# A change to a kernel

A Trainium2 kernel in raw Bass. Each change is traced through the code before it is run; then its result is given, and at the end why.

## The inputs

From the reference program:

~~~python
kernel_name = 'mk_adj_resnorm_d1_adj_512_ba9077'
_drawn_inputs = setup_inputs
def setup_inputs(seed: int = 0):
    np.random.seed(seed)
    _w = jnp.asarray
    def _rec_inputs():
        import jax
        import jax.numpy as jnp
        _gk = jax.random.key(seed)
        x = 7.22e-05 + 1 * jax.random.normal(jax.random.fold_in(_gk, 1), (128, 64, 512), jnp.float32)
        _a = jax.random.bernoulli(jax.random.fold_in(_gk, 2), 0.125, (64, 64))
        _a = jnp.logical_or(_a, jnp.swapaxes(_a, -1, -2))
        _a = jnp.logical_or(_a, jnp.eye(64, dtype=bool))
        adj = _a.astype(jnp.int32)
        return x, adj
    x, adj = _rec_inputs()
    def _L0_gnn_setup():
        import jax, jax.numpy as jnp
        import numpy as np
        LEAKY_ALPHA = 0.01
        NEG_INF = -1000000000.0
        LN_EPS = 1e-05
        def _gat_heads(x, adj, W, a):
            O = W.shape[-1]
            Wh = jnp.einsum('bnf,hfo->bhno', x, W)
            f1 = jnp.einsum('bhno,ho->bhn', Wh, a[:, :O])
            f2 = jnp.einsum('bhno,ho->bhn', Wh, a[:, O:])
            e = f1[:, :, :, None] + f2[:, :, None, :]
            e = jnp.where(e > 0, e, LEAKY_ALPHA * e)
            e = jnp.where(adj[None, None] > 0, e, NEG_INF)
            attn = jax.nn.softmax(e, axis=-1)
            return jnp.einsum('bhnm,bhmo->bhno', attn, Wh)
        key = jax.random.key(seed)
        ks = jax.random.split(key, 10)
        B, N, F_in, F_hid, H, F_out, D_ff = (8, 2048, 512, 512, 4, 512, 512)
        s = 0.05
        return {'enc_inputs': jax.random.normal(ks[0], (B, N, F_in), jnp.float32), 'adj': jax.random.randint(ks[1], (N, N), 0, 2, jnp.int32), 'W_heads': jax.random.normal(ks[2], (H, F_in, F_hid), jnp.float32) * s, 'a_heads': jax.random.normal(ks[3], (H, 2 * F_hid), jnp.float32) * s, 'W_out': jax.random.normal(ks[4], (H * F_hid, F_out), jnp.float32) * s, 'a_out': jax.random.normal(ks[5], (2 * F_out,), jnp.float32) * s, 'w1': jax.random.normal(ks[6], (F_out, D_ff), jnp.float32) * s, 'b1': jnp.zeros((D_ff,), jnp.float32), 'w2': jax.random.normal(ks[7], (D_ff, F_out), jnp.float32) * s, 'b2': jnp.zeros((F_out,), jnp.float32), 'ln_gamma': jnp.ones((F_out,), jnp.float32), 'ln_beta': jnp.zeros((F_out,), jnp.float32)}
    _L0_gnn_all = _L0_gnn_setup()
    _L0_gnn_in = {k: v for k, v in _L0_gnn_all.items() if k in ('W_heads', 'a_heads', 'W_out', 'a_out', 'w1', 'b1', 'w2', 'b2', 'ln_gamma', 'ln_beta', )}
    del _L0_gnn_all
    return {
        "x": x,
        "adj": adj,
        "L0_gnn_W_heads": _L0_gnn_in["W_heads"],
        "L0_gnn_a_heads": _L0_gnn_in["a_heads"],
        "L0_gnn_W_out": _L0_gnn_in["W_out"],
        "L0_gnn_a_out": _L0_gnn_in["a_out"],
        "L0_gnn_w1": _L0_gnn_in["w1"],
        "L0_gnn_b1": _L0_gnn_in["b1"],
        "L0_gnn_w2": _L0_gnn_in["w2"],
        "L0_gnn_b2": _L0_gnn_in["b2"],
        "L0_gnn_ln_gamma": _L0_gnn_in["ln_gamma"],
        "L0_gnn_ln_beta": _L0_gnn_in["ln_beta"],
    }
def setup_inputs(seed=0):
    import zlib
    import numpy as np
    out = dict(_drawn_inputs(seed))
    spreads = {'L0_gnn_b1': (0.0, 0.1),
     'L0_gnn_b2': (0.0, 0.1),
     'L0_gnn_ln_gamma': (1.0, 0.2),
     'L0_gnn_ln_beta': (0.0, 0.1)}
    factors = {}
    for name, (base, spread) in spreads.items():
        noise = np.random.default_rng([zlib.crc32(name.encode()), seed]).standard_normal(out[name].shape)
        drawn = base * np.exp(spread * noise) if base else spread * noise
        out[name] = jnp.asarray(drawn.astype(out[name].dtype))
    for name, factor in factors.items():
        out[name] = (out[name] * factor).astype(out[name].dtype)
    return out
~~~

## The kernel

This version passes the check below. Parts that the changes do not touch are left out, as marked.

~~~python
from contextlib import ExitStack
import numpy as np
def build(nc, x, x_t, adj, w_heads, a_heads, w_out, a_out, w1, b1, w2, b2, gamma, beta, mid, out):
    layers_block(nc, x, x_t, adj, w_heads, a_heads, w_out, a_out, mid)
    ffn_block(nc, x, w1, b1, w2, b2, gamma, beta, mid, out)
def layers_block(nc, x, x_t, adj, w_heads, a_heads, w_out, a_out, mid):
    import concourse.bass as bass
    from concourse import mybir
    F32, F32R = mybir.dt.float32, mybir.dt.float32r
    ALU, ACT = mybir.AluOpType, mybir.ActivationFunctionType
    AX = mybir.AxisListType.X
    P = 128
    N = adj.shape[0]
    NH, F, O = w_heads.shape
    FT = F // P
    OT = O // P
    CB = 4
    CP = CB // 2
    T = CB * N
    CHUNKS = x.shape[0] // T
    TILES = NH * OT
    GQ = FT * CP
    LAG = 3
# ... lines 24 to 27 left out
    with ExitStack() as ctx:
        def sb(name, shape, dt=F32):
            return ctx.enter_context(nc.sbuf_tensor(name, shape, dt))
        def sem(name):
            return ctx.enter_context(nc.semaphore(name))
        wh_hi = sb("wh_hi", [P, NH, FT, O], F32R)
        wh_lo = sb("wh_lo", [P, NH, FT, O], F32R)
        wo_hi = sb("wo_hi", [P, TILES, O], F32R)
        wo_lo = sb("wo_lo", [P, TILES, O], F32R)
        u = sb("u", [P, FT, 2 * NH])
        a_row = sb("a_row", [P, 2, O])
        x_dup = sb("x_dup", [P, F])
# ... lines 40 to 45 left out
        h_full = sb("h_full", [P, 2, T])
        h_hi = sb("h_hi", [P, RING, T], F32R)
        h_lo = sb("h_lo", [P, RING, T], F32R)
        logits = sb("logits", [P, CP, 2 * NH])
# ... lines 50 to 56 left out
        o_buf = sb("o_buf", [P, O])
# ... lines 58 to 67 left out
        limit = sb("limit", [P, N])
        def bank(name):
            return ctx.enter_context(nc.psum_tensor(name, [P, 512], F32))
# ... lines 71 to 80 stand in the diff
            sem("diag_done"), sem("spread_ps"), sem("scores_done"), sem("exps_done"))
        attn_done, attn_t_ps, attn_t_hi_done, attn_t_lo_done = (
            sem("attn_done"), sem("attn_t_ps"), sem("attn_t_hi_done"), sem("attn_t_lo_done"))
        front_step = sem("front_step")
        g_ps, g_hi_done, g_lo_done = sem("g_ps"), sem("g_hi_done"), sem("g_lo_done")
        h_ps_done, h_exp, h_min, h_elu, h_hi_done, h_lo_done, t_done = (
            sem("h_ps_done"), sem("h_exp"), sem("h_min"), sem("h_elu"), sem("h_hi_done"), sem("h_lo_done"),
            sem("t_done"))
        logits2_done, diag2_done, spread2_ps, scores2_done, exps2_done, attn2_done = (
            sem("logits2_done"), sem("diag2_done"), sem("spread2_ps"), sem("scores2_done"), sem("exps2_done"),
            sem("attn2_done"))
        attn2_t_ps, attn2_t_hi_done, attn2_t_lo_done = (
            sem("attn2_t_ps"), sem("attn2_t_hi_done"), sem("attn2_t_lo_done"))
        t_hi_done, t_lo_done, o_ps, o_exp, o_min, o_elu = (
            sem("t_hi_done"), sem("t_lo_done"), sem("o_ps"), sem("o_exp"), sem("o_min"), sem("o_elu"))
        tail_step = sem("tail_step")
        block = ctx.enter_context(nc.Block())
# ... lines 98 to 108 stand in the diff
                eng.wait_ge(what, count)
        def chunks(eng, iteration):
            iteration(0, 0, first=True, last=False)
            iteration(1, 1, first=False, last=False)
            with eng.Fori(1, CHUNKS // 2 - 1, 1) as i:
                iteration(i * 2, 0, first=False, last=False)
                iteration(i * 2 + 1, 1, first=False, last=False)
            iteration(CHUNKS - 2, 0, first=False, last=False)
            iteration(CHUNKS - 1, 1, first=False, last=True)
        @block.sync
        def _(sp):
# ... lines 120 to 139 stand in the diff
                    sp.dma_start(x_dup[half * N:(half + 1) * N, :],
                                 x[bass.ts(c * CB + b, N), :]).then_inc(x_in, 16)
            def load_x_t(c, p):
                if p == 0:
                    after(sp, attn_t_ps, c * CP)
                sp.dma_start(attn_flat[:, p * F:(p + 1) * F], x_t[bass.ts(c * CP + p, P), :])\
                    .then_inc(x_t_in, 16)
# ... lines 147 to 151 left out
            def tail(c):
                for p in range(CP):
                    sp.wait_ge(o_elu, c * CP + p + 1)
                    sp.dma_start(mid[bass.ts(c * CP + p, P), :], o_buf[:, :]).then_inc(mid_out, 16)
# ... lines 156 to 162 stand in the diff
            tail(CHUNKS - 1)
            sp.wait_ge(mid_out, 16 * CP * CHUNKS)
# ... lines 165 to 183 stand in the diff
                    pe.wait_ge(attn_done, c + 1)
                else:
                    pe.wait_ge(attn_t_lo_done, c * CP + p)
                for h in range(NH):
                    twice = attn[:, p, h, :, :].rearrange("p d n -> p (d n)")
                    last = transpose(x_ps[0][:, h * P:(h + 1) * P], twice, ident[:, :])
                last.then_inc(attn_t_ps, 1)
            def gather(c, q):
                ft, p = q // CP, q % CP
# ... lines 193 to 204 stand in the diff
                last.then_inc(g_ps, 1)
            def head(c, v):
# ... lines 207 to 223 stand in the diff
                    hh, hl = (s[:, v % RING, p * P:(p + 1) * P] for s in (h_hi, h_lo))
                    to = t_ps[par][p][:, :]
                    mm(to, hh, wo_hi[:, v, :], start=v == 0, stop=False)
                    mm(to, hh, wo_lo[:, v, :], start=False, stop=False)
                    last = mm(to, hl, wo_hi[:, v, :], start=False, stop=v == TILES - 1)
                last.then_inc(t_done, 1)
            def spread2(c, in_loop):
                pe.wait_ge(diag2_done, c + 1)
                if in_loop:
                    pe.wait_ge(g_lo_done, (c + 2) * GQ)
# ... lines 234 to 242 left out
            def attend2(c, p):
# ... lines 244 to 248 left out
                to = x_ps[1][:, :]
                mm(to, attn2_t_hi[:, p, :], t_hi[:, :], start=True, stop=False)
                mm(to, attn2_t_hi[:, p, :], t_lo[:, :], start=False, stop=False)
# ... lines 252 to 292 stand in the diff
            spread2(CHUNKS - 1, False)
            transpose_attn2(CHUNKS - 1)
            attend2(CHUNKS - 1, 0)
            attend2(CHUNKS - 1, 1)
        @block.scalar
        def _(act):
            copy, exp = ACT.Copy, ACT.Exp
            def g_round(c, q):
                ft, p = q // CP, q % CP
                if q == 0:
# ... lines 303 to 309 stand in the diff
                if b == 0:
                    after(act, g_ps, c * GQ)
                act.activation(x_split[:, b, :], x_dup[:, :], copy).then_inc(x_hi_done, 1)
# ... lines 313 to 328 left out
            def t_round(c, par, p):
# ... lines 330 to 332 left out
                act.activation(t_hi[:, :], t_ps[par][p][:, :], copy).then_inc(t_hi_done, 1)
            def out_exp(c, p):
# ... lines 335 to 337 left out
                act.activation(o_buf[:, :], x_ps[1][:, :], exp).then_inc(o_exp, 1)
            def iteration(c, par, first, last):
                for q in range(GQ):
                    g_round(c, q)
                for v in range(TILES):
# ... lines 343 to 374 stand in the diff
            attn_t_round(0, 0)
            attn_t_round(0, 1)
            chunks(act, iteration)
            c, par = CHUNKS - 1, (CHUNKS - 1) % 2
# ... lines 379 to 382 left out
            t_round(c, par, 1)
            out_exp(c, 1)
# ... lines 385 to 397 stand in the diff
                tt(attn[:, :, :, 0, :], spread_view, f1, ALU.add).then_inc(front_step, 1)
                dve.wait_ge(front_step, base + 1)
                stt(sc, sc, ALPHA, sc, ALU.mult, ALU.max).then_inc(front_step, 1)
                dve.wait_ge(front_step, base + 2)
                tt(sc, sc, limit[:, :].unsqueeze(1).to_broadcast([P, CP * NH, N]), ALU.min)\
                    .then_inc(front_step, 1)
                dve.wait_ge(front_step, base + 3)
                nc.vector.tensor_reduce(row_max[:, :], sc, AX, ALU.max).then_inc(front_step, 1)
                dve.wait_ge(front_step, base + 4)
                tt(sc, sc, row_max[:, :].unsqueeze(2).to_broadcast([P, CP * NH, N]), ALU.subtract)\
                    .then_inc(scores_done, 1)
            def normalise(c):
                base = c * 6 + 4
# ... lines 411 to 413 left out
                nc.vector.reciprocal(row_inv[:, :], row_sum[:, :]).then_inc(front_step, 1)
                dve.wait_ge(front_step, base + 2)
                inv = row_inv[:, :].unsqueeze(2).to_broadcast([P, CP * NH, N])
                tt(attn_copy, scores_g, inv, ALU.mult)
                tt(scores_g, scores_g, inv, ALU.mult).then_inc(attn_done, 1)
            def attn_t_rest(c, p):
                dve.wait_ge(attn_t_hi_done, c * CP + p + 1)
                hi, lo = (s[:, p, :, :].rearrange("p h n -> p (h n)") for s in (attn_t_hi, attn_t_lo))
                tt(lo, x_ps[0][:, :], hi.bitcast(F32), ALU.subtract).then_inc(attn_t_lo_done, 1)
            def g_rest(c, q):
                ft, p = q // CP, q % CP
# ... lines 425 to 431 stand in the diff
                dve.wait_ge(a_row_in, 16 * (NH + 1))
                after(dve, mid_out, c * CP * 16)
                after(dve, diag2_done, c)
                base = c * (2 * CP - 1 + 6)
                for k in range(2 * CP):
                    p, j = k // 2, k % 2
                    done, by = (logits2_done, 1) if k == 2 * CP - 1 else (tail_step, 1)
                    if k:
                        dve.wait_ge(tail_step, base + k)
# ... lines 441 to 443 left out
            def scores2(c):
                base = c * (2 * CP - 1 + 6) + 2 * CP - 1
# ... lines 446 to 459 left out
            def normalise2(c):
                base = c * (2 * CP - 1 + 6) + 2 * CP - 1 + 4
# ... lines 462 to 471 left out
            def attn2_t_rest(c):
                dve.wait_ge(attn2_t_hi_done, c + 1)
                hi, lo = (s[:, :, :].rearrange("p a n -> p (a n)") for s in (attn2_t_hi, attn2_t_lo))
# ... lines 475 to 479 left out
            def out_elu(c, p):
                dve.wait_ge(o_exp, c * CP + p + 1)
                ts(o_buf[:, :], o_buf[:, :], 1.0, -1.0, ALU.min, ALU.add).then_inc(o_min, 1)
                dve.wait_ge(o_min, c * CP + p + 1)
                tt(o_buf[:, :], x_ps[1][:, :], o_buf[:, :], ALU.max).then_inc(o_elu, 1)
            def iteration(c, par, first, last):
                for q in range(GQ):
                    g_rest(c, q)
                if not first:
                    logits2_of(c - 1, 1 - par)
                for v in range(TILES):
                    dve.wait_ge(h_exp, c * TILES + v + 1)
                    full = h_full[:, v % 2, :]
# ... lines 493 to 523 stand in the diff
            dve.wait_ge(limit_done, 1)
# ... lines 525 to 545 stand in the diff
            attn_t_rest(0, 1)
            chunks(dve, iteration)
            c, par = CHUNKS - 1, (CHUNKS - 1) % 2
# ... lines 549 to 557 left out
        def _(pool):
            tt = nc.gpsimd.tensor_tensor
            def x_rest(c, b):
                n = c * CB + b
                pool.wait_ge(x_hi_done, n + 1)
                rest = x_split[N:P, b, :]
# ... lines 564 to 571 stand in the diff
                last.then_inc(diag_done, 1)
            def diagonal2(c):
                pool.wait_ge(logits2_done, c + 1)
                after(pool, attn2_done, c)
                tt(attn2[:, :, :], logits2[:, 1, :].unsqueeze(2).to_broadcast([P, CP, N]),
                   node_ident[:, :].unsqueeze(1).to_broadcast([P, CP, N]), ALU.mult).then_inc(diag2_done, 1)
            def iteration(c, par, first, last):
                if not first:
                    diagonal2(c - 1)
                for v in range(TILES):
                    pool.wait_ge(h_hi_done, c * TILES + v + 1)
                    tt(h_lo[:, v % RING, :], h_full[:, v % 2, :], h_hi[:, v % RING, :].bitcast(F32),
                       ALU.subtract).then_inc(h_lo_done, 1)
                    if not last:
# ... lines 586 to 592 stand in the diff
            pool.wait_ge(const_step, 2)
            nc.gpsimd.memset(same_batch[0:N, 0:N], 1.0).then_inc(const_step, 1)
# ... lines 595 to 597 left out
            nc.gpsimd.affine_select(out=ident[:, :], in_=ident[:, :], compare_op=ALU.not_equal, fill=1.0,
                                    base=0, pattern=[[-1, P]], channel_multiplier=1)\
                .then_inc(const_step, 1)
# ... lines 601 to 606 stand in the diff
            chunks(pool, iteration)
            diagonal2(CHUNKS - 1)
def ffn_block(nc, x, w1, b1, w2, b2, gamma, beta, mid, out):
# ... lines 610 to 613 left out
    P = 128
    F, D = w1.shape
    FT, DT = F // P, D // P
    CP = 2
    T = CP * P
    CHUNKS = x.shape[0] // T
# ... lines 620 to 622 left out
    with ExitStack() as ctx:
        def sb(name, shape, dt=F32):
            return ctx.enter_context(nc.sbuf_tensor(name, shape, dt))
        def sem(name):
            return ctx.enter_context(nc.semaphore(name))
# ... lines 628 to 632 left out
        b2_row, gamma_row, beta_row = sb("b2_row", [P, F]), sb("gamma_row", [P, F]), sb("beta_row", [P, F])
# ... lines 634 to 636 left out
        ob = sb("ob", [P, CP, F])
        xb = sb("xb", [P, CP, F])
        ot_hi, ot_lo = sb("ot_hi", [P, FT, T], F32R), sb("ot_lo", [P, FT, T], F32R)
        hid = sb("hid", [P, 2, T])
        hid_hi, hid_lo = sb("hid_hi", [P, DT, T], F32R), sb("hid_lo", [P, DT, T], F32R)
# ... lines 642 to 650 stand in the diff
        ot_ps = [bank(f"ot_ps{k}") for k in range(2)]
        hid_ps = [bank(f"hid_ps{k}") for k in range(2)]
        y_ps = [bank(f"y_ps{k}") for k in range(2)]
        w_in, row_in, o_load, x_load, store = (
            sem("w_in"), sem("row_in"), [sem(f"o_load{k}") for k in range(2)],
            [sem(f"x_load{k}") for k in range(2)], [sem(f"store{p}") for p in range(CP)])
        w_hi, w_lo, eye0, eye = sem("w_hi"), sem("w_lo"), sem("eye0"), sem("eye")
        ot_ps_done, ot_hi_done, ot_lo_done = sem("ot_ps_done"), sem("ot_hi_done"), sem("ot_lo_done")
        hid_ps_done, hid_done, hid_hi_done, hid_lo_done = (
# ... lines 660 to 672 stand in the diff
            with eng.Fori(1, CHUNKS // 2 - 1, 1) as i:
                iteration(i * 2, 0, last=False)
                iteration(i * 2 + 1, 1, last=False)
            iteration(CHUNKS - 2, 0, last=False)
            iteration(CHUNKS - 1, 1, last=True)
        @block.sync
        def _(sp):
            sp.dma_start(w1_f[:, :, :], w1.rearrange("(a p) d -> p a d", p=P)).then_inc(w_in, 16)
            sp.dma_start(w2_f[:, :, :], w2.rearrange("(a p) f -> p a f", p=P)).then_inc(w_in, 16)
            sp.dma_start(b1_col[:, :], b1).then_inc(row_in, 16)
            for to, row in ((b2_row, b2), (gamma_row, gamma), (beta_row, beta)):
                sp.dma_start(to[:, :], row.partition_broadcast(P)).then_inc(row_in, 16)
            def load(c, par):
# ... lines 686 to 688 left out
                sp.dma_start(o_in[:, par, :, :], mid_v[:, bass.ds(c * CP, CP), :]).then_inc(o_load[par], 16)
                sp.dma_start(x_in[:, par, :, :], x_v[:, bass.ds(c * CP, CP), :]).then_inc(x_load[par], 16)
            def save(c):
                for p in range(CP):
                    sp.wait_ge(res_done, c * CP + p + 1)
                    sp.dma_start(out[bass.ts(c * CP + p, P), :], res[:, p, :]).then_inc(store[p], 16)
            def iteration(c, par, last):
                if not last:
                    load(c + 1, 1 - par)
                save(c)
            load(0, 0)
            chunks(sp, iteration)
            for p in range(CP):
                sp.wait_ge(store[p], 16 * CHUNKS)
        @block.tensor
        def _(pe):
            mm, transpose = nc.tensor.matmul, nc.tensor.transpose
# ... lines 706 to 713 left out
            def iteration(c, par, last, next_turn):
                for dt in range(DT):
# ... lines 716 to 718 left out
                    to = hid_ps[dt % 2][:, 0:T]
# ... lines 720 to 727 left out
                for p in range(CP):
                    after(pe, y_done, (c - 1) * CP + p + 1)
                    for dt in range(DT):
# ... lines 731 to 733 left out
                        to = y_ps[p][:, :]
# ... lines 735 to 749 left out
        def _(act):
            def ot_round(c):
                for p in range(CP):
                    act.wait_ge(ot_ps_done, c * CP + p + 1)
                    after(act, hid_ps_done, c * DT)
# ... lines 755 to 762 stand in the diff
                        .then_inc(hid_done, 1)
                    act.wait_ge(hid_done, c * DT + dt + 1)
                    if dt == 0:
                        after(act, y_ps_done, c * CP)
# ... lines 767 to 780 stand in the diff
            act.wait_ge(eye, 2)
# ... lines 782 to 787 stand in the diff
            def ot_rest(c):
                for p in range(CP):
                    dve.wait_ge(ot_hi_done, c * CP + p + 1)
# ... lines 791 to 832 stand in the diff
            dve.wait_ge(w_hi, 2)
            tt(w2_lo[:, :, :], w2_f[:, :, :], w2_hi[:, :, :].bitcast(F32), ALU.subtract).then_inc(w_lo, 1)
# ... lines 835 to 840 stand in the diff
            def sums(c, par, turn):
                for p in range(CP):
                    n = c * CP + p
                    pool.wait_ge(o_load[par], turn * 16)
                    after(pool, y_done, n - CP + 1)
                    tt(ob[:, p, :], o_in[:, par, p, :], b2_row[:, :], ALU.add).then_inc(ob_done, 1)
                    pool.wait_ge(x_load[par], turn * 16)
                    after(pool, z_done, n - CP + 1)
                    tt(xb[:, p, :], x_in[:, par, p, :], beta_row[:, :], ALU.add).then_inc(xb_done, 1)
# ... lines 850 to 858 left out
            nc.gpsimd.affine_select(out=ident[:, :], in_=ident[:, :], compare_op=ALU.not_equal, fill=1.0,
                                    base=0, pattern=[[-1, P]], channel_multiplier=1).then_inc(eye, 1)
# ... lines 861 to 892 left out
~~~

## The check

Each version is built for the chip and then run in the instruction-level simulator with its race detector on. The run must end, and the outputs must be finite and agree with the reference within bounds. A version can fail by a data race, a semaphore race, a deadlock, NaN or inf, wrong values, a read of memory that it has not written, or a refusal by the build. The simulator fills memory that was never written with NaN and refuses most reads of bytes that still belong to an earlier tile.

## Change 1, to the kernel above

~~~diff
--- before.py
+++ after.py
@@ -71,10 +71,13 @@
         t_ps = [[bank(f"t_ps{k}{p}") for p in range(CP)] for k in range(2)]
         h_ps = [bank(f"h_ps{k}") for k in range(2)]
         x_ps = [bank(f"x_ps{k}") for k in range(2)]
+        g_banks = h_ps + x_ps
         adj_in, a_row_in, stage_in = sem("adj_in"), sem("a_row_in"), [sem(f"stage_in{k}") for k in range(4)]
+        wo_in = [sem(f"wo_in{k}") for k in range(3)]
         x_in, x_t_in, mid_out = sem("x_in"), sem("x_t_in"), sem("mid_out")
         const_step, const_done, limit_done = sem("const_step"), sem("const_done"), sem("limit_done")
-        stage_hi, stage_lo, u_done = sem("stage_hi"), sem("stage_lo"), sem("u_done")
+        wh_hi_done, wh_lo_done, u_done = sem("wh_hi_done"), sem("wh_lo_done"), sem("u_done")
+        wo_hi_done, wo_lo_done = sem("wo_hi_done"), sem("wo_lo_done")
         x_hi_done, x_lo_done = sem("x_hi_done"), sem("x_lo_done")
         logits_ps, logits_sb = sem("logits_ps"), sem("logits_sb")
         diag_done, spread_ps, scores_done, exps_done = (
@@ -98,11 +101,11 @@
         attn_flat = attn[:, :, :, :, :].rearrange("p a h d n -> p (a h d n)")
         attn_g = attn[:, :, :, :, :].rearrange("p a h d n -> p (a h) d n")
         scores_g, attn_copy = attn_g[:, :, 0, :], attn_g[:, :, 1, :]
-        stage = [attn_flat[:, 0:F], o_buf[:, :], h_full[:, :, :].rearrange("p a t -> p (a t)"),
-                 attn_flat[:, F:2 * F]]
+        stage = [attn_flat[:, 0:F], attn_flat[:, F:2 * F], h_full[:, :, :].rearrange("p a t -> p (a t)"),
+                 x_dup[:, :]]
+        wo_stage = [o_buf[:, :], a_row[:, 0, :], a_row[:, 1, :]]
         tiles = [(w_heads[h, ft * P:(ft + 1) * P, :], wh_hi[:, h, ft, :], wh_lo[:, h, ft, :])
                  for h in range(NH) for ft in range(FT)]
-        tiles += [(w_out[k * P:(k + 1) * P, :], wo_hi[:, k, :], wo_lo[:, k, :]) for k in range(TILES)]
         HEAD_TILES = NH * FT
         def after(eng, what, count):
             if not isinstance(count, int) or count > 0:
@@ -120,20 +123,17 @@
             for half in range(2):
                 sp.dma_start(adj_i[half * N:(half + 1) * N, :], adj).then_inc(adj_in, 16)
             for i, (source, _, _) in enumerate(tiles):
-                if i < HEAD_TILES and i % FT == 0:
+                if i % FT == 0:
                     h = i // FT
                     after(sp, u_done, 2 * FT * h)
                     sp.dma_start(a_row[:, :, :].rearrange("p a o -> p (a o)"),
                                  a_heads[h:h + 1, :].partition_broadcast(P)).then_inc(a_row_in, 16)
                 if i >= 4:
-                    sp.wait_ge(stage_lo, i - 3)
-                    if i - 4 < HEAD_TILES:
-                        sp.wait_ge(u_done, 2 * (i - 3))
+                    sp.wait_ge(wh_lo_done, i - 3)
+                    sp.wait_ge(u_done, 2 * (i - 3))
                 sp.dma_start(stage[i % 4], source).then_inc(stage_in[i % 4], 16)
+            sp.wait_ge(wh_lo_done, HEAD_TILES)
             sp.wait_ge(u_done, 2 * HEAD_TILES)
-            sp.dma_start(a_row[:, :, :].rearrange("p a o -> p (a o)"),
-                         a_out[0:1, :].partition_broadcast(P)).then_inc(a_row_in, 16)
-            sp.wait_ge(stage_lo, len(tiles))
             def load_x(c, b):
                 after(sp, x_lo_done, c * CB + b)
                 for half in range(2):
@@ -156,7 +156,11 @@
             def iteration(c, par, first, last):
                 if not last:
                     front(c + 1)
-                if not first:
+                if first:
+                    sp.wait_ge(wo_lo_done, TILES)
+                    sp.dma_start(a_row[:, :, :].rearrange("p a o -> p (a o)"),
+                                 a_out[0:1, :].partition_broadcast(P)).then_inc(a_row_in, 16)
+                else:
                     tail(c - 1)
             front(0)
             chunks(sp, iteration)
@@ -165,19 +169,17 @@
         @block.tensor
         def _(pe):
             mm, transpose = nc.tensor.matmul, nc.tensor.transpose
-            def logits_of(c, p):
-                if p == 0:
-                    pe.wait_ge(x_t_in, (c + 1) * CP * 16)
-                    after(pe, g_lo_done, c * GQ - 1)
-                else:
-                    pe.wait_ge(logits_sb, c * CP + p)
-                for ft in range(FT):
-                    last = mm(x_ps[0][:, 0:2 * NH], attn_flat[:, p * F + ft * P:p * F + (ft + 1) * P], u[:, ft, :],
-                              start=ft == 0, stop=ft == FT - 1)
+            def logits_of(c):
+                pe.wait_ge(x_t_in, (c + 1) * CP * 16)
+                after(pe, g_lo_done, c * GQ - 1)
+                for p in range(CP):
+                    for ft in range(FT):
+                        last = mm(x_ps[0][:, p * 2 * NH:(p + 1) * 2 * NH],
+                                  attn_flat[:, p * F + ft * P:p * F + (ft + 1) * P], u[:, ft, :],
+                                  start=ft == 0, stop=ft == FT - 1)
                 last.then_inc(logits_ps, 1)
             def spread(c):
                 pe.wait_ge(diag_done, c + 1)
-                pe.wait_ge(logits_sb, c * CP + CP)
                 mm(x_ps[0][:, :], same_batch[:, :], scores_g, start=True, stop=True).then_inc(spread_ps, 1)
             def transpose_attn(c, p):
                 if p == 0:
@@ -193,12 +195,14 @@
                 if q == 0:
                     pe.wait_ge(attn_t_lo_done, c * CP + CP)
                     pe.wait_ge(x_lo_done, (c + 1) * CB)
-                elif q == 1:
+                if q < 2:
+                    after(pe, h_elu, c * TILES - 1 + q)
+                elif q == 3:
                     after(pe, o_elu, (c - 1) * CP)
-                else:
-                    pe.wait_ge(g_lo_done, c * GQ + q - 1)
+                elif q > 3:
+                    pe.wait_ge(g_lo_done, c * GQ + q - 3)
                 for b in range(2):
-                    to = x_ps[q % 2][:, b * T:(b + 1) * T]
+                    to = g_banks[q % 4][:, b * T:(b + 1) * T]
                     xb = x_split[:, 2 * p + b, ft * P:(ft + 1) * P]
                     mm(to, xb, attn_t_hi[:, p, :, b * N:(b + 1) * N], start=True, stop=False)
                     last = mm(to, xb, attn_t_lo[:, p, :, b * N:(b + 1) * N], start=False, stop=True)
@@ -207,17 +211,21 @@
                 h, ot = v // OT, v % OT
                 after(pe, h_elu, c * TILES + v - 1)
                 to = h_ps[v % 2][:, 0:T]
+                if v == 1:
+                    pe.wait_ge(g_lo_done, (c + 1) * GQ)
                 for ft in range(FT):
                     if v == 0:
-                        pe.wait_ge(g_lo_done, c * GQ + (ft + 1) * CP)
+                        pe.wait_ge(g_lo_done, c * GQ + max((ft + 1) * CP, 5))
                     w_hi = wh_hi[:, h, ft, ot * P:(ot + 1) * P]
                     w_lo = wh_lo[:, h, ft, ot * P:(ot + 1) * P]
                     mm(to, w_hi, g_hi[:, h, ft, :], start=ft == 0, stop=False)
                     mm(to, w_hi, g_lo[:, h, ft, :], start=False, stop=False)
                     last = mm(to, w_lo, g_hi[:, h, ft, :], start=False, stop=ft == FT - 1)
                 last.then_inc(h_ps_done, 1)
-            def add_out(c, par, v):
+            def add_out(c, par, v, first=False):
                 pe.wait_ge(h_lo_done, c * TILES + v + 1)
+                if first:
+                    pe.wait_ge(wo_lo_done, v + 1)
                 if v == 0:
                     after(pe, t_lo_done, (c - 1) * CP)
                 for p in range(CP):
@@ -252,41 +260,38 @@
                 mm(to, attn2_t_lo[:, p, :], t_hi[:, :], start=False, stop=True).then_inc(o_ps, 1)
             def iteration(c, par, first, last):
                 for q in range(GQ):
+                    if q in (0, 2, 5) and not first:
+                        add_out(c - 1, 1 - par, TILES - LAG + q // 2, isinstance(c, int) and c == 1)
                     gather(c, q)
-                    if q in (1, 3, 5) and not first:
-                        add_out(c - 1, 1 - par, TILES - LAG + q // 2)
                 for v in range(TILES):
                     head(c, v)
                     if v >= LAG:
-                        add_out(c, par, v - LAG)
+                        add_out(c, par, v - LAG, first)
                     if not first:
                         if v == 1:
                             spread2(c - 1, True)
-                        if v == 5:
+                        if v == 7:
                             transpose_attn2(c - 1)
-                        if v == 7:
+                        if v == 9:
                             attend2(c - 1, 0)
-                        if v == 9:
+                        if v == 12:
                             attend2(c - 1, 1)
                     if not last:
                         if v == 1:
-                            logits_of(c + 1, 0)
-                        if v == 3:
-                            logits_of(c + 1, 1)
-                        if v == 6:
+                            logits_of(c + 1)
+                        if v == 5:
                             spread(c + 1)
-                        if v == 11:
+                        if v == 12:
                             transpose_attn(c + 1, 0)
-                        if v == 13:
+                        if v == 14:
                             transpose_attn(c + 1, 1)
             pe.wait_ge(u_done, 2 * HEAD_TILES)
             pe.wait_ge(const_done, 1)
-            logits_of(0, 0)
-            logits_of(0, 1)
+            logits_of(0)
             spread(0)
             transpose_attn(0, 0)
             transpose_attn(0, 1)
-            pe.wait_ge(stage_lo, len(tiles))
+            pe.wait_ge(wh_lo_done, HEAD_TILES)
             chunks(pe, iteration)
             for v in range(TILES - LAG, TILES):
                 add_out(CHUNKS - 1, (CHUNKS - 1) % 2, v)
@@ -303,7 +308,7 @@
                     after(act, h_ps_done, c * TILES)
                 act.wait_ge(g_ps, c * GQ + q + 1)
                 to = g_hi[:, :, ft, p * P:(p + 1) * P].rearrange("p h (b n) -> p b h n", b=2)
-                act.activation(to, x_ps[q % 2][:, :].rearrange("p (b h n) -> p b h n", b=2, h=NH), copy)\
+                act.activation(to, g_banks[q % 4][:, :].rearrange("p (b h n) -> p b h n", b=2, h=NH), copy)\
                     .then_inc(g_hi_done, 1)
             def x_round(c, b):
                 act.wait_ge(x_in, (c * CB + b + 1) * 32)
@@ -343,32 +348,46 @@
                     act.wait_ge(h_ps_done, c * TILES + v + 1)
                     after(act, h_lo_done, c * TILES + v - 1)
                     act.activation(h_full[:, v % 2, :], h_ps[v % 2][:, 0:T], exp).then_inc(h_exp, 1)
-                    if not first:
-                        if v == 3:
+                    if first:
+                        wo_round(v)
+                        if v > 0 and v + 2 < TILES:
+                            act.wait_ge(wo_lo_done, v)
+                            load_wo(v + 2)
+                    else:
+                        if v == 4:
                             exps2(c - 1)
-                        if v == 6:
+                        if v == 8:
                             attn2_t_round(c - 1)
                             t_round(c - 1, 1 - par, 0)
-                        if v == 8:
+                        if v == 10:
                             out_exp(c - 1, 0)
                             t_round(c - 1, 1 - par, 1)
-                        if v == 10:
+                        if v == 13:
                             out_exp(c - 1, 1)
                     if not last:
                         if v in (1, 3, 5, 7):
                             x_round(c + 1, v // 2)
                         if v == 9:
                             exps(c + 1)
-                        if v == 12:
+                        if v == 13:
                             attn_t_round(c + 1, 0)
-                        if v == 14:
+                        if v == 15:
                             attn_t_round(c + 1, 1)
                     act.wait_ge(h_elu, c * TILES + v + 1)
                     after(act, t_done, c * TILES + v - LAG)
                     act.activation(h_hi[:, v % RING, :], h_full[:, v % 2, :], copy).then_inc(h_hi_done, 1)
+            def load_wo(k):
+                act.dma_start(wo_stage[k % 3], w_out[k * P:(k + 1) * P, :]).then_inc(wo_in[k % 3], 16)
+            def wo_round(k):
+                act.wait_ge(wo_in[k % 3], 16 * (k // 3 + 1))
+                act.activation(wo_hi[:, k, :], wo_stage[k % 3], copy).then_inc(wo_hi_done, 1)
+            load_wo(0)
             for i, (_, hi, _) in enumerate(tiles):
                 act.wait_ge(stage_in[i % 4], 16 * (i // 4 + 1))
-                act.activation(hi, stage[i % 4], copy).then_inc(stage_hi, 1)
+                act.activation(hi, stage[i % 4], copy).then_inc(wh_hi_done, 1)
+            act.wait_ge(u_done, 2 * HEAD_TILES)
+            load_wo(1)
+            load_wo(2)
             for b in range(CB):
                 x_round(0, b)
             exps(0)
@@ -385,13 +404,14 @@
         @block.vector
         def _(dve):
             tt, ts, stt = nc.vector.tensor_tensor, nc.vector.tensor_scalar, nc.vector.scalar_tensor_tensor
-            def logits_out(c, p):
-                dve.wait_ge(logits_ps, c * CP + p + 1)
+            def logits_out(c):
+                dve.wait_ge(logits_ps, c + 1)
                 after(dve, diag_done, c)
-                nc.vector.tensor_copy(logits[:, p, :], x_ps[0][:, 0:2 * NH]).then_inc(logits_sb, 1)
+                nc.vector.tensor_copy(logits[:, :, :].rearrange("p a k -> p (a k)"),
+                                      x_ps[0][:, 0:CP * 2 * NH]).then_inc(logits_sb, 1)
             def scores(c):
                 dve.wait_ge(spread_ps, c + 1)
-                dve.wait_ge(logits_sb, (c + 1) * CP)
+                dve.wait_ge(logits_sb, c + 1)
                 spread_view = x_ps[0][:, :].rearrange("p (a h n) -> p a h n", a=CP, h=NH)
                 f1 = logits[:, :, 0:NH].unsqueeze(3).to_broadcast([P, CP, NH, N])
                 sc, base = scores_g, c * 6
@@ -425,7 +445,7 @@
                 dve.wait_ge(g_hi_done, c * GQ + q + 1)
                 hi, lo = (s[:, :, ft, p * P:(p + 1) * P].rearrange("p h (b n) -> p b h n", b=2)
                           for s in (g_hi, g_lo))
-                tt(lo, x_ps[q % 2][:, :].rearrange("p (b h n) -> p b h n", b=2, h=NH), hi.bitcast(F32),
+                tt(lo, g_banks[q % 4][:, :].rearrange("p (b h n) -> p b h n", b=2, h=NH), hi.bitcast(F32),
                    ALU.subtract).then_inc(g_lo_done, 1)
             def logits2_of(c, par):
                 dve.wait_ge(t_done, (c + 1) * TILES)
@@ -493,31 +513,33 @@
                     ts(full, full, 1.0, -1.0, ALU.min, ALU.add).then_inc(h_min, 1)
                     dve.wait_ge(h_min, c * TILES + v + 1)
                     tt(full, h_ps[v % 2][:, 0:T], full, ALU.max).then_inc(h_elu, 1)
-                    if not first:
-                        if v == 2:
+                    if first:
+                        dve.wait_ge(wo_hi_done, v + 1)
+                        tt(wo_lo[:, v, :], wo_stage[v % 3], wo_hi[:, v, :].bitcast(F32), ALU.subtract)\
+                            .then_inc(wo_lo_done, 1)
+                    else:
+                        if v == 3:
                             scores2(c - 1)
-                        if v == 4:
+                        if v == 5:
                             normalise2(c - 1)
-                        if v == 6:
+                        if v == 8:
                             attn2_t_rest(c - 1)
                             t_rest(c - 1, 1 - par, 0)
-                        if v == 8:
+                        if v == 10:
                             out_elu(c - 1, 0)
                             t_rest(c - 1, 1 - par, 1)
-                        if v == 10:
+                        if v == 13:
                             out_elu(c - 1, 1)
                     if not last:
                         if v == 2:
-                            logits_out(c + 1, 0)
-                        if v == 4:
-                            logits_out(c + 1, 1)
+                            logits_out(c + 1)
                         if v == 7:
                             scores(c + 1)
                         if v == 10:
                             normalise(c + 1)
-                        if v == 12:
+                        if v == 13:
                             attn_t_rest(c + 1, 0)
-                        if v == 14:
+                        if v == 15:
                             attn_t_rest(c + 1, 1)
             dve.wait_ge(adj_in, 32)
             ts(limit[:, :], adj_i[:, :], 0.0, OPEN, ALU.is_gt, ALU.mult).then_inc(limit_done, 1)
@@ -525,21 +547,17 @@
             ts(limit[:, :], limit[:, :], MASKED, None, ALU.add).then_inc(limit_done, 1)
             dve.wait_ge(limit_done, 2)
             nc.vector.memset(attn2_bd[:, :, :], 0.0)
-            for i, (_, hi, lo) in enumerate(tiles):
+            for i in range(HEAD_TILES):
+                h, ft = i // FT, i % FT
                 dve.wait_ge(stage_in[i % 4], 16 * (i // 4 + 1))
-                if i < HEAD_TILES:
-                    h, ft = i // FT, i % FT
-                    dve.wait_ge(a_row_in, 16 * (h + 1))
-                    for j in range(2):
-                        after(dve, u_done, 2 * i + j - 1)
-                        nc.vector.tensor_tensor_reduce(
-                            out=h_ps[j][:, :], in0=stage[i % 4], in1=a_row[:, j, :], scale=1.0, scalar=0.0,
-                            op0=ALU.mult, op1=ALU.add, accum_out=u[:, ft, j * NH + h:j * NH + h + 1])\
-                            .then_inc(u_done, 1)
-                dve.wait_ge(stage_hi, i + 1)
-                tt(lo, stage[i % 4], hi.bitcast(F32), ALU.subtract).then_inc(stage_lo, 1)
-            logits_out(0, 0)
-            logits_out(0, 1)
+                dve.wait_ge(a_row_in, 16 * (h + 1))
+                for j in range(2):
+                    after(dve, u_done, 2 * i + j - 1)
+                    nc.vector.tensor_tensor_reduce(
+                        out=h_ps[j][:, :], in0=stage[i % 4], in1=a_row[:, j, :], scale=1.0, scalar=0.0,
+                        op0=ALU.mult, op1=ALU.add, accum_out=u[:, ft, j * NH + h:j * NH + h + 1])\
+                        .then_inc(u_done, 1)
+            logits_out(0)
             scores(0)
             normalise(0)
             attn_t_rest(0, 0)
@@ -564,8 +582,8 @@
                 tt(rest, x_dup[N:P, :], rest.bitcast(F32), ALU.subtract).then_inc(x_lo_done, 1)
                 pool.wait_ge(x_lo_done, n + 1)
             def diagonal(c):
-                pool.wait_ge(logits_sb, (c + 1) * CP)
-                pool.wait_ge(logits_ps, (c + 1) * CP)
+                pool.wait_ge(logits_sb, c + 1)
+                pool.wait_ge(logits_ps, c + 1)
                 for p in range(CP):
                     last = tt(attn[:, p, :, 0, :], logits[:, p, NH:2 * NH].unsqueeze(2).to_broadcast([P, NH, N]),
                               node_ident[:, :].unsqueeze(1).to_broadcast([P, NH, N]), ALU.mult)
@@ -586,7 +604,7 @@
                         if v in (2, 4, 6, 8):
                             pool.wait_ge(h_lo_done, c * TILES + v + 1)
                             x_rest(c + 1, v // 2 - 1)
-                        if v == 5:
+                        if v == 3:
                             diagonal(c + 1)
             nc.gpsimd.memset(same_batch[:, :], 0.0).then_inc(const_step, 1)
             nc.gpsimd.memset(ident[:, :], 0.0).then_inc(const_step, 1)
@@ -601,6 +619,10 @@
             pool.wait_ge(const_step, 5)
             tt(node_ident[:, :], ident[:, 0:N], ident[:, N:P], ALU.add).then_inc(const_done, 1)
             pool.wait_ge(const_done, 1)
+            for i, (_, hi, lo) in enumerate(tiles):
+                pool.wait_ge(wh_hi_done, i + 1)
+                tt(lo, stage[i % 4], hi.bitcast(F32), ALU.subtract).then_inc(wh_lo_done, 1)
+            pool.wait_ge(wh_lo_done, HEAD_TILES)
             for b in range(CB):
                 x_rest(0, b)
             diagonal(0)
@@ -642,9 +664,10 @@
         y = sb("y", [P, CP, F])
         z = sb("z", [P, CP, F])
         res = sb("res", [P, CP, F])
-        stats = sb("stats", [P, 2, 6])
-        moments = sb("moments", [P, 2, 2])
-        spread = sb("spread_b", [P, 2, 2])
+        stats = sb("stats", [P, 2, CP, 6])
+        moments = sb("moments", [P, 2, CP, 2])
+        std = sb("std", [P, 2, CP])
+        inv_std = sb("inv_std", [P, 2, CP])
         eps = sb("eps", [P, 1])
         def bank(name):
             return ctx.enter_context(nc.psum_tensor(name, [P, 512], F32))
@@ -660,13 +683,15 @@
             sem("hid_ps_done"), sem("hid_done"), sem("hid_hi_done"), sem("hid_lo_done"))
         y_ps_done, ob_done, xb_done = sem("y_ps_done"), sem("ob_done"), sem("xb_done")
         y_done, mean_done, std_done, z_done = sem("y_done"), sem("mean_done"), sem("std_done"), sem("z_done")
-        mean2_done, std2_done, res_done, norm_step = (
-            sem("mean2_done"), sem("std2_done"), sem("res_done"), sem("norm_step"))
-        aggr_turn = sem("aggr_turn")
+        mean2_done, std2_done, res_done = sem("mean2_done"), sem("std2_done"), sem("res_done")
+        stats_done, inv_done = [sem(f"stats_done{k}") for k in range(2)], [sem(f"inv_done{k}") for k in range(2)]
+        scaled, aggr_turn = sem("scaled"), sem("aggr_turn")
         block = ctx.enter_context(nc.Block())
         def after(eng, what, count):
             if not isinstance(count, int) or count > 0:
                 eng.wait_ge(what, count)
+        def first_of(c):
+            return isinstance(c, int) and c == 0
         def chunks(eng, iteration):
             iteration(0, 0, last=False)
             iteration(1, 1, last=False)
@@ -755,8 +780,13 @@
                     act.activation(ot_hi[:, :, p * P:(p + 1) * P],
                                    ot_ps[p][:, :].rearrange("p (f n) -> p f n", f=FT), ACT.Copy)\
                         .then_inc(ot_hi_done, 1)
+            def deviation(c, k, ready, done):
+                act.wait_ge(ready, (c + 1) * CP)
+                act.activation(std[:, k, :], moments[:, k, :, 1], ACT.Sqrt, bias=eps[:, :]).then_inc(done, 1)
             def iteration(c, par, last):
                 for dt in range(DT):
+                    if dt == 2 and not first_of(c):
+                        deviation(c - 1, 0, mean_done, std_done)
                     act.wait_ge(hid_ps_done, c * DT + dt + 1)
                     after(act, hid_lo_done, c * DT + dt - 1)
                     act.activation(hid[:, dt % 2, :], hid_ps[dt % 2][:, 0:T], ACT.Relu, bias=b1_col[:, dt:dt + 1])\
@@ -767,14 +797,8 @@
                     act.activation(hid_hi[:, dt, :], hid[:, dt % 2, :], ACT.Copy).then_inc(hid_hi_done, 1)
                 if not last:
                     ot_round(c + 1)
-                for p in range(CP):
-                    n = c * CP + p
-                    act.wait_ge(mean_done, n + 1)
-                    act.activation(spread[:, 0, 0:1], moments[:, 0, 1:2], ACT.Sqrt, bias=eps[:, :])\
-                        .then_inc(std_done, 1)
-                    act.wait_ge(mean2_done, n + 1)
-                    act.activation(spread[:, 1, 0:1], moments[:, 1, 1:2], ACT.Sqrt, bias=eps[:, :])\
-                        .then_inc(std2_done, 1)
+                if not first_of(c):
+                    deviation(c - 1, 1, mean2_done, std2_done)
             act.wait_ge(w_in, 32)
             act.activation(w1_hi[:, :, :], w1_f[:, :, :], ACT.Copy).then_inc(w_hi, 1)
             act.activation(w2_hi[:, :, :], w2_f[:, :, :], ACT.Copy).then_inc(w_hi, 1)
@@ -782,6 +806,8 @@
             act.wait_ge(row_in, 64)
             ot_round(0)
             chunks(act, iteration)
+            deviation(CHUNKS - 1, 0, mean_done, std_done)
+            deviation(CHUNKS - 1, 1, mean2_done, std2_done)
         @block.vector
         def _(dve):
             tt, ts, stt = nc.vector.tensor_tensor, nc.vector.tensor_scalar, nc.vector.scalar_tensor_tensor
@@ -791,42 +817,48 @@
                     hi, lo = (s[:, :, p * P:(p + 1) * P] for s in (ot_hi, ot_lo))
                     tt(lo, ot_ps[p][:, :].rearrange("p (f n) -> p f n", f=FT), hi.bitcast(F32), ALU.subtract)\
                         .then_inc(ot_lo_done, 1)
-            def norms(c, p):
-                n = c * CP + p
-                base = n * 5
-                dve.wait_ge(y_ps_done, n + 1)
-                dve.wait_ge(ob_done, n + 1)
-                tt(y[:, p, :], y_ps[p][:, :], ob[:, p, :], ALU.add).then_inc(y_done, 1)
-                dve.wait_ge(y_done, n + 1)
-                nc.vector.bn_stats(stats[:, 0, :], y[:, p, :]).then_inc(norm_step, 1)
-                dve.wait_ge(norm_step, base + 1)
+            def moments_of(c, k, source, step, ready):
+                for p in range(CP):
+                    dve.wait_ge(step, c * CP + p + 1)
+                    nc.vector.bn_stats(stats[:, k, p, :], source[:, p, :]).then_inc(stats_done[k], 1)
+                dve.wait_ge(stats_done[k], (c + 1) * CP)
                 dve.sem_inc(aggr_turn, 1)
-                nc.vector.bn_aggr(moments[:, 0, :], stats[:, 0, :]).then_inc(mean_done, 1)
-                dve.wait_ge(mean_done, n + 1)
-                stt(z[:, p, :], y[:, p, :], moments[:, 0, 0:1], gamma_row[:, :], ALU.subtract, ALU.mult)\
-                    .then_inc(norm_step, 1)
-                dve.wait_ge(std_done, n + 1)
-                nc.vector.reciprocal(spread[:, 0, 1:2], spread[:, 0, 0:1]).then_inc(norm_step, 1)
-                dve.wait_ge(norm_step, base + 3)
-                dve.wait_ge(xb_done, n + 1)
-                stt(z[:, p, :], z[:, p, :], spread[:, 0, 1:2], xb[:, p, :], ALU.mult, ALU.add)\
-                    .then_inc(z_done, 1)
-                dve.wait_ge(z_done, n + 1)
-                nc.vector.bn_stats(stats[:, 1, :], z[:, p, :]).then_inc(norm_step, 1)
-                dve.wait_ge(norm_step, base + 4)
-                dve.sem_inc(aggr_turn, 1)
-                nc.vector.bn_aggr(moments[:, 1, :], stats[:, 1, :]).then_inc(mean2_done, 1)
-                dve.wait_ge(std2_done, n + 1)
-                nc.vector.reciprocal(spread[:, 1, 1:2], spread[:, 1, 0:1]).then_inc(norm_step, 1)
-                dve.wait_ge(norm_step, base + 5)
-                after(dve, store[p], c * 16)
-                ts(res[:, p, :], z[:, p, :], moments[:, 1, 0:1], spread[:, 1, 1:2], ALU.subtract, ALU.mult)\
-                    .then_inc(res_done, 1)
+                for p in range(CP):
+                    nc.vector.bn_aggr(moments[:, k, p, :], stats[:, k, p, :]).then_inc(ready, 1)
+            def inverse(c, k, done):
+                dve.wait_ge(done, c + 1)
+                nc.vector.reciprocal(inv_std[:, k, :], std[:, k, :]).then_inc(inv_done[k], 1)
+                dve.wait_ge(inv_done[k], c + 1)
+            def norms(c, last):
+                for p in range(CP):
+                    dve.wait_ge(y_ps_done, c * CP + p + 1)
+                    dve.wait_ge(ob_done, c * CP + p + 1)
+                    tt(y[:, p, :], y_ps[p][:, :], ob[:, p, :], ALU.add).then_inc(y_done, 1)
+                moments_of(c, 0, y, y_done, mean_done)
+                for p in range(CP):
+                    dve.wait_ge(mean_done, c * CP + p + 1)
+                    stt(z[:, p, :], y[:, p, :], moments[:, 0, p, 0:1], gamma_row[:, :], ALU.subtract,
+                        ALU.mult).then_inc(scaled, 1)
+                inverse(c, 0, std_done)
+                for p in range(CP):
+                    dve.wait_ge(xb_done, c * CP + p + 1)
+                    dve.wait_ge(scaled, c * CP + p + 1)
+                    stt(z[:, p, :], z[:, p, :], inv_std[:, 0, p:p + 1], xb[:, p, :], ALU.mult, ALU.add)\
+                        .then_inc(z_done, 1)
+                moments_of(c, 1, z, z_done, mean2_done)
+                if not last:
+                    ot_rest(c + 2)
+                inverse(c, 1, std2_done)
+                for p in range(CP):
+                    after(dve, store[p], c * 16)
+                    dve.wait_ge(mean2_done, c * CP + p + 1)
+                    ts(res[:, p, :], z[:, p, :], moments[:, 1, p, 0:1], inv_std[:, 1, p:p + 1],
+                       ALU.subtract, ALU.mult).then_inc(res_done, 1)
             def iteration(c, par, last):
-                if not last:
-                    ot_rest(c + 1)
-                for p in range(CP):
-                    norms(c, p)
+                if first_of(c):
+                    ot_rest(1)
+                else:
+                    norms(c - 1, last)
             nc.vector.memset(eps[:, :], EPS).then_inc(eye, 1)
             dve.wait_ge(w_hi, 1)
             tt(w1_lo[:, :, :], w1_f[:, :, :], w1_hi[:, :, :].bitcast(F32), ALU.subtract).then_inc(w_lo, 1)
@@ -835,6 +867,7 @@
             dve.wait_ge(row_in, 64)
             ot_rest(0)
             chunks(dve, iteration)
+            norms(CHUNKS - 1, True)
         @block.gpsimd
         def _(pool):
             tt = nc.gpsimd.tensor_tensor
~~~

### Trace

1. Hunks in order.
- Names: `g_banks = h_ps + x_ps`; semaphores `wo_in`, `wh_*_done` and `wo_*_done`.
- Staging: `stage[1]` and `stage[3]` move to `attn_flat[:, F:2 * F]` and `x_dup`; `wo_stage` is `o_buf` and the two `a_row` halves; `tiles` loses w_out.
- SP of layers: new waits; the `a_out` load moves into the first iteration.
- PE of layers: one `logits_of` per chunk; `spread` loses a wait; gathers use four banks; `head` and `add_out` get new waits; `v` slots move.
- ACT of layers: `wo_round`, `load_wo`, new slots.
- DVE of layers: one `logits_out`, `wo_lo` in chunk 0, `u` loop alone. Pool: `wh_lo` loop, `diagonal` at v=3.
- FFN: stats buffers per p; ACT `deviation` one chunk late; DVE `norms` one chunk late with `ot_rest(c + 2)` inside it. The SP code of the FFN has no hunk.

2. Do the staging buffers get overwritten early? Tile i=4 reloads `stage[0]` after `wh_lo_done` 1 and `u_done` 2. Pool's lo waits `wh_hi_done`, so both the ACT and Pool reads are over, and DVE's are covered by `u_done`. `x_dup` and `attn_flat` are refilled only after `wh_lo_done` 16 and `u_done` 32. `h_full` is first rewritten by ACT behind `h_ps_done`, which PE raises after `pe.wait_ge(wh_lo_done, HEAD_TILES)`. Pool's operands are all SBUF.

3. w_out in chunk 0: loads 0, 1, 2 come first, with 1 and 2 behind `u_done` 32, which frees `a_row`. At v=1 ACT waits `wo_lo_done` 1 and loads k=3 into slot 0, which k=0 has left. At v=13 it loads k=15. Each `wo_in` has one DMA in flight, and the waits 16, 32, ... match. DVE at v-1 does `wo_lo` right after `h_elu`, needing only `wo_round(v-1)`, so there is no cycle. PE's `add_out` for tiles 0 to 12 waits `wo_lo_done` v+1; tiles 13 to 15 run in chunk 1 with the flag `c == 1` true. The `a_out` load follows `wo_lo_done` 16, and `logits2_of` waits `a_row_in` 80.

4. Gather banks: q=0 and q=4 use `h_ps[0]`, q=1 and 5 `h_ps[1]`, q=2 and 6 `x_ps[0]`, q=3 and 7 `x_ps[1]`. At c=1, q=0 waits `h_elu` 15 (v=14 used bank 0) and q=1 waits 16. q=2 is covered by `attn_t_lo_done`. At c=1, q=3 has no `o_elu` wait, but `head(0, 1)` already waited `g_lo_done` 8. At c=2, q=3 waits `o_elu` 2. q=4 waits c*8+1. `head` v=0 needs q=4 read out: `max(..., 5)`. v=1 needs q=5 read out: the wait for (c+1)*8 exceeds it.

5. `logits_of` opens two groups in one bank. Does the second start destroy the first? Per the PSUM page of the Trainium skill, start clears the bits of the bank but not the data, and the first group is already complete. Columns 0:8 and 8:16 match the flattened `logits` copy. `logits_of(c+1)` waits `g_lo_done` (c+1)*8-1, which is q=6, the last user of `x_ps[0]`. `spread` dropped `logits_sb`, yet `diag_done` comes from Pool after `pool.wait_ge(logits_sb, c + 1)`.

6. Layers slots, middle chunk: spread2 PE v1, scores2 DVE v3, exps2 ACT v4, normalise2 DVE v5, transpose PE v7, rounds v8, attend2 PE v9, out v10, attend2 PE v12, out v13. For the next chunk: logits PE v1, out DVE v2, diagonal Pool v3, spread PE v5, scores DVE v7, exps ACT v9, normalise DVE v10, transposes PE v12 and v14, rounds v13 and v15. Each consumer's slot follows its producer's. Several bodies here are left out; nothing printed forms a cycle.

7. FFN buffers: `moments[:, k, :, 1]` is [128, 2] into `std[:, k, :]`, also [128, 2], with one increment per chunk and `inverse` waiting c+1. Reuse of `moments` by the next chunk follows DVE's wait on `std_done` or `std2_done`. `scaled`, `z_done` and `stats_done` count 2 per chunk and are waited before each dependent read. `deviation(c-1, 0)` before dt=2 needs `mean_done` 2c, raised by `norms(c-1)` without any later ACT work. These counts agree.

8. Does `ot_rest(c + 2)` inside `norms(c)` have its inputs? Run DVE by hand. Setup: `ot_rest(0)`. Iteration 0: `ot_rest(1)`. Iteration 1: `norms(0, False)`, which adds y, forms moments, z and second moments, then calls `ot_rest(2)`. Only after that come `inverse(0, 1, std2_done)` and the `ts` with `.then_inc(res_done, 1)`. So the first `res_done` increment lies behind `dve.wait_ge(ot_hi_done, c * CP + p + 1)` with c=2, that is 5 and then 6.

9. Who raises `ot_hi_done` to 5? ACT's `ot_round(2)` in iteration 1, after `act.wait_ge(ot_ps_done, 5)`. That count means PE has transposed chunk 2, whose data is in `o_in`. The PE lines are left out, but the only printed fill of `o_in` is `load`: `sp.dma_start(o_in[:, par, :, :], mid_v[...])`, with completion on `o_load[par]`. PE cannot correctly transpose chunk 2 before that DMA.

10. When does SP issue `load(2, 0)`? SP runs `load(0, 0)`, then iteration 0: `load(1, 1)`, `save(0)`. Then iteration 1: `load(2, 0)`, `save(1)`. `save(0)` starts with `sp.wait_ge(res_done, 1)`. Hence load(2) waits for `res_done` 1, which waits for `ot_rest(2)`, then `ot_hi_done` 5, then `ot_ps_done` 5, then the chunk 2 transpose, then load(2). The cycle is closed.

11. Can another path open it? The lines left out inside `load` can only precede its DMAs, not move the call ahead of `save(0)`. `res_done` is incremented only by the `ts` in `norms`. Before the change, `ot_rest(c + 1)` preceded `norms(c)`, and load(c+1) precedes `save(c)`, so the lookahead was one chunk on both sides. Now DVE looks two chunks ahead of the result while SP loads only one ahead. Had PE transposed without waiting for the load, that would be a race on `o_in`, and the version that passes must hold such a wait.

12. Weighing: the layers block and the FFN counts close on the printed lines. The FFN cycle between SP, PE, ACT and DVE is met at chunk 0's result on every schedule, since no timing changes a queue's order. The forecast is that the run stalls with SP on `res_done` and DVE on `ot_hi_done`. The residual doubt lies in the unseen PE transpose lines.

Verdict before the run: it deadlocks (chance of passing: 4 in 100).

### Result

The version deadlocked.

~~~text
DeadlockException: Deadlock detected!
simulate(): machine quiescent with 8 timeline(s) still parked — deadlock:
  Core 0: ACT waits for PE, PE waits for SP, SP waits for DVE, DVE waits for ACT.
  The program has branches, so an instruction said to be still to come may never run.
  Core 0: ACT is stuck at I-6680 (EventSemaphore, just before kernel.py:780): ot_ps_done (Sem171) is 4 and must be >= 5. PE I-6153 (Matmult, kernel.py:736) would add 1, but comes 4 instructions after I-6149, where PE is stuck; 7 more instructions would add to it.
  Core 0: PE is stuck at I-6149 (EventSemaphore, just before kernel.py:736): o_load0 (Sem161) is 16 and must be >= 32. SP I-5894 (DMACopy, kernel.py:714) would add 16, but comes 3 instructions after I-5888, where SP is stuck; 1 more instruction would add to it.
  Core 0: SP is stuck at I-5888 (DMACopy, kernel.py:719): res_done (Sem187) is 0 and must be >= 1. DVE I-6921 (TensorScalarPtr, kernel.py:855) would add 1, but comes 4 instructions after I-6914, where DVE is stuck; 11 more instructions would add to it.
  Core 0: DVE is stuck at I-6914 (TensorTensor, kernel.py:818): ot_hi_done (Sem172) is 4 and must be >= 5. ACT I-6681 (Activation, kernel.py:780) would add 1, but comes 1 instruction after I-6680, where ACT is stuck; 7 more instructions would add to it.
  Core 0: PL is stuck at I-7260 (RegisterAlu, just before kernel.py:887): hid_hi_done (Sem176) is 8 and must be >= 9. ACT I-6707 (Activation, kernel.py:797) would add 1, but comes 11 instruction
~~~

## Trying a fix

Step 10 found it: SP, parked on `res_done` 0 of 1 in `save(0)`, holds back the load that PE's `o_load0` 32 needs; ACT's `ot_ps_done` 5 and DVE's `ot_hi_done` 5 complete the cycle. Saving one chunk late puts `load(c + 2)` before `save(c)`.

~~~diff
--- before.py
+++ after.py
@@ -721,7 +721,9 @@
                 if not last:
                     load(c + 1, 1 - par)
-                save(c)
+                if not first_of(c):
+                    save(c - 1)
             load(0, 0)
             chunks(sp, iteration)
+            save(CHUNKS - 1)
             for p in range(CP):
                 sp.wait_ge(store[p], 16 * CHUNKS)
~~~

SP now issues `load(2, 0)` before `save(0)`, and every chunk is still saved once, so the `store` counts hold. The last save follows the loop, as the last `norms` does. The risk is input slot reuse: `load(c + 1)` no longer follows `save(c - 1)`, so the left-out lines of `load` must wait for all readers of chunk c-1. They likely do. A later fault in the FFN, hidden by the stall, is the smaller doubt. Chance of passing: 86 in 100.

The patched version passed the check.

The run confirms that the cycle is gone and that the `store` counts close; it was not made on a chip. The check found no race on `o_in` or `x_in`, so the forecast's "They likely do", a guess at left-out lines, met no contradiction. The patch cures the fault. It gives up the earlier queue place of the stores: all but those of the last two chunks now stand behind one more load.

## Why change 1 failed

The rule comes from the code and the message: each engine's stream stops at an unmet wait, so a lookahead can be met only if no increment it needs stands behind a wait for a result that follows it. Before the change `ot_rest(c + 1)` looked no further ahead than `load(c + 1, 1 - par)`, which kept `save(c)` safe. A chip would hang too: the Trainium skill's page on debugging hangs names unsatisfiable semaphore waits as a cause. The failing version was not run on a chip.

The trace in hindsight. Steps 8 to 10 decided it, and they hold. Steps 9 and 11 inferred PE's wait on the load from left-out lines; the message settles it. Step 6 also rested partly on left-out bodies. The run reached the FFN block, and the patched version leaves the layers block as it was, so its slot order and `wo_in` counts hold in the simulator. The FFN counts of step 7 hold there too, since the one patched place is SP's order of loads and saves.

To carry over. When a consumer is delayed by a chunk and a lookahead such as `ot_rest(c + 2)` is placed before its result, check every queue that both loads ahead and waits for that result: the load for chunk c + 2 must be issued before the wait on chunk c's result.
